# Startup loads split by semaphore in the front phase, and first-chunk decay work regrouped in the Mamba prologue

A Trainium2 kernel in raw Bass, reviewed for correctness before it was run.

## The reference

~~~python
import numpy as np
import jax
import jax.numpy as jnp
def _softmax(x, axis=-1):
    return jax.nn.softmax(x, axis=axis)
def _gelu(x):
    return jax.nn.gelu(x, approximate=True)
def _silu(x):
    return jax.nn.silu(x)
def _sigmoid(x):
    return jax.nn.sigmoid(x)
def _layernorm(x, axis=-1, eps=1e-05):
    m = jnp.mean(x, axis=axis, keepdims=True)
    v = jnp.var(x, axis=axis, keepdims=True)
    return (x - m) / jnp.sqrt(v + eps)
def _scatter_add(tgt, idx, src, axis=0):
    return tgt.at[idx].add(src)
def _segment_sum(src, seg, n):
    return jax.ops.segment_sum(src, seg, n)
kernel_name = 'mk_prb_d1_jaxref_r4_476f96'
def setup_inputs(seed: int=0):
    np.random.seed(seed)
    _w = jnp.asarray
    def _L0_attn_setup():
        import jax, jax.numpy as jnp
        import numpy as np
        D_MODEL = 512
        D_STATE = 128
        D_CONV = 4
        EXPAND = 2
        HEADDIM = 64
        NGROUPS = 1
        CHUNK = 64
        D_INNER = EXPAND * D_MODEL
        NHEADS = D_INNER // HEADDIM
        HG = NHEADS // NGROUPS
        CONV_DIM = D_INNER + 2 * NGROUPS * D_STATE
        D_IN_PROJ = 2 * D_INNER + 2 * NGROUPS * D_STATE + NHEADS
        BATCH = 2
        SEQLEN = 512
        EPS = 1e-05
        def _mamba2(u, in_proj_w, conv_w, conv_b, dt_bias, A_log, D_skip, norm_w, out_proj_w):
            b, l, _ = u.shape
            nc = l // CHUNK
            zxbcdt = u @ in_proj_w.T
            z = zxbcdt[..., :D_INNER]
            xBC = zxbcdt[..., D_INNER:D_INNER + CONV_DIM]
            dt = jax.nn.softplus(zxbcdt[..., D_INNER + CONV_DIM:] + dt_bias)
            xp = jnp.pad(xBC, ((0, 0), (D_CONV - 1, 0), (0, 0)))
            conv = conv_b + sum((conv_w[:, k] * xp[:, k:k + l, :] for k in range(D_CONV)))
            xBC = jax.nn.silu(conv)
            x = xBC[..., :D_INNER].reshape(b, l, NHEADS, HEADDIM)
            Bm = xBC[..., D_INNER:D_INNER + NGROUPS * D_STATE].reshape(b, l, NGROUPS, D_STATE)
            Cm = xBC[..., D_INNER + NGROUPS * D_STATE:].reshape(b, l, NGROUPS, D_STATE)
            A = -jnp.exp(A_log)
            xc = x.reshape(b, nc, CHUNK, NGROUPS, HG, HEADDIM)
            dtc = dt.reshape(b, nc, CHUNK, NGROUPS, HG)
            Bc = Bm.reshape(b, nc, CHUNK, NGROUPS, D_STATE)
            Cc = Cm.reshape(b, nc, CHUNK, NGROUPS, D_STATE)
            dA = jnp.transpose(dtc * A.reshape(NGROUPS, HG), (0, 3, 4, 1, 2))
            dA_cs = jnp.cumsum(dA, axis=-1)
            seg = dA_cs[..., :, None] - dA_cs[..., None, :]
            tri = jnp.tril(jnp.ones((CHUNK, CHUNK), bool))
            Lmat = jnp.where(tri, jnp.exp(seg), 0.0)
            xdt = xc * dtc[..., None]
            CB = jnp.einsum('bclgn,bcsgn->bcgls', Cc, Bc)
            Y_diag = jnp.einsum('bcgls,bgHcls,bcsgHp->bclgHp', CB, Lmat, xdt)
            decay_states = jnp.exp(dA_cs[..., -1:] - dA_cs)
            states = jnp.einsum('bcsgn,bgHcs,bcsgHp->bcgHpn', Bc, decay_states, xdt)
            chunk_decay = jnp.exp(dA_cs[..., -1])
            def step(carry, inp):
                st, dec = inp
                return (carry * dec[..., None, None] + st, carry)
            _, prev = jax.lax.scan(step, jnp.zeros_like(states[:, 0]), (jnp.moveaxis(states, 1, 0), jnp.moveaxis(chunk_decay, -1, 0)))
            prev = jnp.moveaxis(prev, 0, 1)
            Y_off = jnp.einsum('bclgn,bcgHpn,bgHcl->bclgHp', Cc, prev, jnp.exp(dA_cs))
            y = (Y_diag + Y_off).reshape(b, l, NHEADS, HEADDIM) + x * D_skip[None, None, :, None]
            y = y.reshape(b, l, D_INNER)
            y = y * jax.nn.silu(z)
            yg = y.reshape(b, l, NGROUPS, D_INNER // NGROUPS)
            yg = yg * jax.lax.rsqrt(jnp.mean(yg * yg, axis=-1, keepdims=True) + EPS)
            y = yg.reshape(b, l, D_INNER) * norm_w
            return y @ out_proj_w.T
        ks = jax.random.split(jax.random.key(seed), 8)
        u = jax.random.normal(ks[0], (BATCH, SEQLEN, D_MODEL), jnp.float32)
        in_proj_w = jax.random.normal(ks[1], (D_IN_PROJ, D_MODEL), jnp.float32) * D_MODEL ** (-0.5)
        conv_w = jax.random.normal(ks[2], (CONV_DIM, D_CONV), jnp.float32) * D_CONV ** (-0.5)
        conv_b = jax.random.normal(ks[3], (CONV_DIM,), jnp.float32) * 0.1
        dt = jnp.exp(jax.random.uniform(ks[4], (NHEADS,), jnp.float32) * (np.float32(np.log(0.1)) - np.float32(np.log(0.001))) + np.float32(np.log(0.001)))
        dt = jnp.clip(dt, 0.0001, None)
        dt_bias = dt + jnp.log(-jnp.expm1(-dt))
        A_log = jnp.log(jax.random.uniform(ks[5], (NHEADS,), jnp.float32, minval=1.0, maxval=16.0))
        D_skip = jnp.ones((NHEADS,), jnp.float32)
        norm_w = jnp.ones((D_INNER,), jnp.float32)
        out_proj_w = jax.random.normal(ks[6], (D_MODEL, D_INNER), jnp.float32) * D_INNER ** (-0.5)
        return dict(u=u, in_proj_w=in_proj_w, conv_w=conv_w, conv_b=conv_b, dt_bias=dt_bias, A_log=A_log, D_skip=D_skip, norm_w=norm_w, out_proj_w=out_proj_w)
    _L0_attn_in = _L0_attn_setup()
    def _L0_ffn_setup():
        import jax, jax.numpy as jnp
        import numpy as np
        TOP_K = 2
        def moe_forward(x, w_gate_router, w_gate_proj, w_up_proj, w_down_proj):
            E = w_gate_router.shape[0]
            scores = jnp.einsum('bsd,ed->bse', x, w_gate_router)
            topk_scores, topk_idx = jax.lax.top_k(scores, TOP_K)
            topk_probs = jax.nn.softmax(topk_scores, axis=-1)
            weights = jnp.sum(topk_probs[..., None] * jax.nn.one_hot(topk_idx, E, dtype=x.dtype), axis=-2)
            gate = jnp.einsum('bsd,efd->bsef', x, w_gate_proj)
            up = jnp.einsum('bsd,efd->bsef', x, w_up_proj)
            hidden = jax.nn.silu(gate) * up
            out = jnp.einsum('bsef,edf,bse->bsd', hidden, w_down_proj, weights)
            return out
        key = jax.random.key(seed)
        k1, k2, k3, k4, k5 = jax.random.split(key, 5)
        B, S, D, E, F = (2, 256, 512, 8, 192)
        scale_in = 1.0 / np.sqrt(D)
        scale_ff = 1.0 / np.sqrt(F)
        return {'x': jax.random.normal(k1, (B, S, D), dtype=jnp.float32), 'w_gate_router': jax.random.normal(k2, (E, D), dtype=jnp.float32) * scale_in, 'w_gate_proj': jax.random.normal(k3, (E, F, D), dtype=jnp.float32) * scale_in, 'w_up_proj': jax.random.normal(k4, (E, F, D), dtype=jnp.float32) * scale_in, 'w_down_proj': jax.random.normal(k5, (E, D, F), dtype=jnp.float32) * scale_ff}
    _L0_ffn_in = _L0_ffn_setup()
    _d = {'L0_attn_u': _L0_attn_in['u'], 'L0_attn_in_proj_w': _L0_attn_in['in_proj_w'], 'L0_attn_conv_w': _L0_attn_in['conv_w'], 'L0_attn_conv_b': _L0_attn_in['conv_b'], 'L0_attn_dt_bias': _L0_attn_in['dt_bias'], 'L0_attn_A_log': _L0_attn_in['A_log'], 'L0_attn_D_skip': _L0_attn_in['D_skip'], 'L0_attn_norm_w': _L0_attn_in['norm_w'], 'L0_attn_out_proj_w': _L0_attn_in['out_proj_w'], 'L0_ffn_w_gate_router': _L0_ffn_in['w_gate_router'], 'L0_ffn_w_gate_proj': _L0_ffn_in['w_gate_proj'], 'L0_ffn_w_up_proj': _L0_ffn_in['w_up_proj'], 'L0_ffn_w_down_proj': _L0_ffn_in['w_down_proj']}
    _x0 = _d['L0_attn_u']
    _d['L0_attn_u'] = jax.random.normal(jax.random.fold_in(jax.random.key(seed), 1), (1, 2048, 512), dtype=_x0.dtype)
    del _x0
    return _d
def reference(L0_attn_u, L0_attn_in_proj_w, L0_attn_conv_w, L0_attn_conv_b, L0_attn_dt_bias, L0_attn_A_log, L0_attn_D_skip, L0_attn_norm_w, L0_attn_out_proj_w, L0_ffn_w_gate_router, L0_ffn_w_gate_proj, L0_ffn_w_up_proj, L0_ffn_w_down_proj):
    def _L0_attn_ref(u, in_proj_w, conv_w, conv_b, dt_bias, A_log, D_skip, norm_w, out_proj_w):
        import jax, jax.numpy as jnp
        import numpy as np
        D_MODEL = 512
        D_STATE = 128
        D_CONV = 4
        EXPAND = 2
        HEADDIM = 64
        NGROUPS = 1
        CHUNK = 64
        D_INNER = EXPAND * D_MODEL
        NHEADS = D_INNER // HEADDIM
        HG = NHEADS // NGROUPS
        CONV_DIM = D_INNER + 2 * NGROUPS * D_STATE
        D_IN_PROJ = 2 * D_INNER + 2 * NGROUPS * D_STATE + NHEADS
        BATCH = 2
        SEQLEN = 512
        EPS = 1e-05
        def _mamba2(u, in_proj_w, conv_w, conv_b, dt_bias, A_log, D_skip, norm_w, out_proj_w):
            b, l, _ = u.shape
            nc = l // CHUNK
            zxbcdt = u @ in_proj_w.T
            z = zxbcdt[..., :D_INNER]
            xBC = zxbcdt[..., D_INNER:D_INNER + CONV_DIM]
            dt = jax.nn.softplus(zxbcdt[..., D_INNER + CONV_DIM:] + dt_bias)
            xp = jnp.pad(xBC, ((0, 0), (D_CONV - 1, 0), (0, 0)))
            conv = conv_b + sum((conv_w[:, k] * xp[:, k:k + l, :] for k in range(D_CONV)))
            xBC = jax.nn.silu(conv)
            x = xBC[..., :D_INNER].reshape(b, l, NHEADS, HEADDIM)
            Bm = xBC[..., D_INNER:D_INNER + NGROUPS * D_STATE].reshape(b, l, NGROUPS, D_STATE)
            Cm = xBC[..., D_INNER + NGROUPS * D_STATE:].reshape(b, l, NGROUPS, D_STATE)
            A = -jnp.exp(A_log)
            xc = x.reshape(b, nc, CHUNK, NGROUPS, HG, HEADDIM)
            dtc = dt.reshape(b, nc, CHUNK, NGROUPS, HG)
            Bc = Bm.reshape(b, nc, CHUNK, NGROUPS, D_STATE)
            Cc = Cm.reshape(b, nc, CHUNK, NGROUPS, D_STATE)
            dA = jnp.transpose(dtc * A.reshape(NGROUPS, HG), (0, 3, 4, 1, 2))
            dA_cs = jnp.cumsum(dA, axis=-1)
            seg = dA_cs[..., :, None] - dA_cs[..., None, :]
            tri = jnp.tril(jnp.ones((CHUNK, CHUNK), bool))
            Lmat = jnp.where(tri, jnp.exp(seg), 0.0)
            xdt = xc * dtc[..., None]
            CB = jnp.einsum('bclgn,bcsgn->bcgls', Cc, Bc)
            Y_diag = jnp.einsum('bcgls,bgHcls,bcsgHp->bclgHp', CB, Lmat, xdt)
            decay_states = jnp.exp(dA_cs[..., -1:] - dA_cs)
            states = jnp.einsum('bcsgn,bgHcs,bcsgHp->bcgHpn', Bc, decay_states, xdt)
            chunk_decay = jnp.exp(dA_cs[..., -1])
            def step(carry, inp):
                st, dec = inp
                return (carry * dec[..., None, None] + st, carry)
            _, prev = jax.lax.scan(step, jnp.zeros_like(states[:, 0]), (jnp.moveaxis(states, 1, 0), jnp.moveaxis(chunk_decay, -1, 0)))
            prev = jnp.moveaxis(prev, 0, 1)
            Y_off = jnp.einsum('bclgn,bcgHpn,bgHcl->bclgHp', Cc, prev, jnp.exp(dA_cs))
            y = (Y_diag + Y_off).reshape(b, l, NHEADS, HEADDIM) + x * D_skip[None, None, :, None]
            y = y.reshape(b, l, D_INNER)
            y = y * jax.nn.silu(z)
            yg = y.reshape(b, l, NGROUPS, D_INNER // NGROUPS)
            yg = yg * jax.lax.rsqrt(jnp.mean(yg * yg, axis=-1, keepdims=True) + EPS)
            y = yg.reshape(b, l, D_INNER) * norm_w
            return y @ out_proj_w.T
        return _mamba2(u, in_proj_w, conv_w, conv_b, dt_bias, A_log, D_skip, norm_w, out_proj_w)
    def _L0_ffn_ref(x, w_gate_router, w_gate_proj, w_up_proj, w_down_proj):
        import jax, jax.numpy as jnp
        import numpy as np
        TOP_K = 2
        def moe_forward(x, w_gate_router, w_gate_proj, w_up_proj, w_down_proj):
            E = w_gate_router.shape[0]
            scores = jnp.einsum('bsd,ed->bse', x, w_gate_router)
            topk_scores, topk_idx = jax.lax.top_k(scores, TOP_K)
            topk_probs = jax.nn.softmax(topk_scores, axis=-1)
            weights = jnp.sum(topk_probs[..., None] * jax.nn.one_hot(topk_idx, E, dtype=x.dtype), axis=-2)
            gate = jnp.einsum('bsd,efd->bsef', x, w_gate_proj)
            up = jnp.einsum('bsd,efd->bsef', x, w_up_proj)
            hidden = jax.nn.silu(gate) * up
            out = jnp.einsum('bsef,edf,bse->bsd', hidden, w_down_proj, weights)
            return out
        return moe_forward(x, w_gate_router, w_gate_proj, w_up_proj, w_down_proj)
    x = L0_attn_u
    xn = _layernorm(x, axis=-1)
    x = x + _L0_attn_ref(xn, L0_attn_in_proj_w, L0_attn_conv_w, L0_attn_conv_b, L0_attn_dt_bias, L0_attn_A_log, L0_attn_D_skip, L0_attn_norm_w, L0_attn_out_proj_w) + _L0_ffn_ref(xn, L0_ffn_w_gate_router, L0_ffn_w_gate_proj, L0_ffn_w_up_proj, L0_ffn_w_down_proj)
    return x
_drawn_inputs = setup_inputs
def setup_inputs(seed=0):
    import zlib
    import numpy as np
    out = dict(_drawn_inputs(seed))
    spreads = {'L0_attn_D_skip': (1.0, 0.2), 'L0_attn_norm_w': (1.0, 0.2)}
    factors = {}
    for name, (base, spread) in spreads.items():
        noise = np.random.default_rng([zlib.crc32(name.encode()), seed]).standard_normal(out[name].shape)
        drawn = base * np.exp(spread * noise) if base else spread * noise
        out[name] = jnp.asarray(drawn.astype(out[name].dtype))
    for name, factor in factors.items():
        out[name] = (out[name] * factor).astype(out[name].dtype)
    return out
~~~

## The kernel before

This version passed the check below.

Parts that the change does not touch are left out, as marked.

~~~python
from contextlib import ExitStack
import concourse.bass as bass
from concourse import mybir
ALU = mybir.AluOpType
ACT = mybir.ActivationFunctionType
AX = mybir.AxisListType
F32 = mybir.dt.float32
F32R = mybir.dt.float32r
BF16 = mybir.dt.bfloat16
U32 = mybir.dt.uint32
I32 = mybir.dt.int32
P = 128
TOKENS, D = 2048, 512
KD = D // P
INNER, STATE, HEADS, HD, TAPS = 1024, 128, 16, 64, 4
XB = INNER // P
CB = XB + 2
E, F = 8, 192
FH = F // 2
T = TOKENS // P
G = T // 2
GT = 2 * P
C = HEADS + E
J = 2 * T + E - 1
SIZES = {F32: 4, F32R: 4, BF16: 2, U32: 4, I32: 4}
ROW = {}
for _name, _n in (("rank", E), ("full", T), ("before", E * E), ("tile", J), ("iota", P), ("tok_tile", 2 * T)):
    ROW[_name] = slice(sum(s.stop - s.start for s in ROW.values()), sum(s.stop - s.start for s in ROW.values()) + _n)
ROW_N = max(s.stop for s in ROW.values())
EPS = 1e-5
BIG = 1.0e30
# ... lines 32 to 41 left out
def block(nc, x, w_in, w_dtr, w_out, conv_w, conv_b, dt_bias, a_log, d_skip, norm_w,
          w_gu, w_down, ident_in, tri_in, stri_in, row_in, part_in, out):
    ctx = ExitStack()
    with ctx:
        def sem(name):
            return ctx.enter_context(nc.semaphore(name))
        def dram(name, shape):
            return nc.dram_tensor(name, shape, F32, kind="Internal").ap()
# ... lines 50 to 56 left out
        lasting = Area(nc, start, top)
        ident = lasting("ident", [P, P])
        tri = lasting("tri", [P, P])
        cs_tok = lasting("cs_tok", [P, T, HEADS])
# ... lines 61 to 79 left out
        with nc.Block() as engines:
            front_parts = front(nc, Area(nc, lasting.at, top - weights_size), sem, x, w_dtr, dt_bias, a_log,
                                w_gu, w_down, ident_in, tri_in, stri_in, row_in, part_in, xn_d, xt_d, cs_d,
                                ident, tri, cs_tok, dt_tok, slot_u, prob, idx, eidx, packed, guh, gul, dh, dl, odd_stage, front_done)
            expert_parts = experts(nc, Area(nc, lasting.at + PRE * slice_size, top - weights_size), sem, w_in, win_stage, stage_in,
                                   xn_d, y_d, ident, idx, eidx, packed, guh, gul, dh, dl, front_done)
            mamba_parts = mamba(nc, Area(nc, lasting.at, top), win_stage, stage_in, ended, experts.y_out, sem, x,
                                w_in, w_out, conv_w, conv_b, d_skip, norm_w, xt_d, cs_d, y_d, ident, tri, cs_tok,
                                dt_tok, slot_u, prob, out)
            for name in ("sync", "gpsimd", "scalar", "vector", "tensor"):
# ... lines 90 to 97 left out
PRE = 2
CR = 1
# ... lines 100 to 117 left out
def front(nc, area, sem, x, w_dtr_in, dt_bias, a_log, w_gu, w_down, ident_in, tri_in, stri_in, row_in, part_in,
          xn_d, xt_d, cs_d, ident, tri, cs_tok, dt_tok, slot_u, prob, idx, eidx, packed, guh, gul, dh, dl,
          odd_stage, front_done):
    with ExitStack() as ctx:
        sb = area
        def pb(name, shape):
            return ctx.enter_context(nc.psum_tensor(name, shape, F32))
# ... lines 125 to 135 left out
        bias_bc = sb("bias_bc", [P, HEADS])
        alog_bc = sb("alog_bc", [P, HEADS])
        a_bc = sb("a_bc", [P, HEADS])
        over = Area(nc, area.at, area.end)
        xin = [sb(f"xin{i}", [P, 2, D]) for i in range(2)]
        xt = [sb(f"xt{i}", [P, KD, GT]) for i in range(2)]
        gur, dr = [sb("gur0", [P, KD, 2 * F]), odd_stage[0]], [sb("dr0", [FH, 2, D]), odd_stage[1]]
# ... lines 143 to 145 left out
        cst_rows = over("cst_rows", [HEADS, T, P])
        ones_b = over("ones_b", [P, P], BF16)
        earlier = over("earlier", [P, T, E], BF16)
        sums = [over(f"sums{i}", [P, T, E], BF16) for i in range(2)]
        stri_b = over("stri_b", [P, P], BF16)
        picks = over("picks", [P, T, E], BF16)
        tot = over("tot", [P, E])
        gt = over("gt", [P, E, T])
        tiles = over("tiles", [P, E])
        base = over("base", [P, E])
        end = over("end", [P, E])
        slots = over("slots", [P, 2, T])
        hi_u = over("hi_u", [P, 2 * T], U32)
        lo_u = over("lo_u", [P, 2 * T], U32)
        hi_f = over("hi_f", [P, 2 * T])
        lo_f = over("lo_f", [P, 2 * T])
        in_tile = over("in_tile", [P, 2 * T, J], BF16)
        who = over("who", [P, 2 * T, 2 * J], BF16)
        place = over("place", [P, 2 * T, P], BF16)
        tokf = over("tokf", [P, J])
        ecmp = over("ecmp", [1, J, E])
        ef = over("ef", [1, J + 1])
        pf = over("pf", [1, (J - 3) // 2])
        pt = [pb(f"pt{i}", [P, KD, P]) for i in range(2)]
        pr = pb("pr", [C, GT])
        prt = pb("prt", [P, 2, C])
        pcs = pb("pcs", [P, T, HEADS])
        pct = pb("pct", [HEADS, 4, P])
        ppos = pb("ppos", [P, T, E])
        ptot = pb("ptot", [P, 128])
        ptok = ptot
        consts_in = sem("consts_in")
        x_in = [sem(f"x_in{i}") for i in range(2)]
        w_in = [sem(f"ew_in{i}") for i in range(2)]
        w_hi = sem("ew_hi")
        gu_lo = sem("gu_lo")
        d_lo = sem("d_lo")
        mv_done = sem("mv_done")
        rstd_done = sem("rstd_done")
        xn_done = sem("xn_done")
        xn_out = sem("xn_out")
        tr_done = sem("tr_done")
        xt_done = sem("xt_done")
        xt_out = [sem(f"xt_out{i}") for i in range(2)]
        r_done = sem("r_done")
        rt_done = sem("rt_done")
        rtr_done = sem("rtr_done")
        rr_done = sem("rr_done")
        st_chain = sem("st_chain")
        a_done = sem("a_done")
        nh_done = sem("nh_done")
        e1, e2 = sem("e1"), sem("e2")
        b1, b2 = sem("b1"), sem("b2")
        rows_stored = sem("rows_stored")
        idx_done = sem("idx_done")
        picks_done = sem("picks_done")
        pos_done = sem("pos_done")
        who_done = sem("who_done")
        tok_done = sem("tok_done")
        decay_done = sem("decay_done")
        cs_ready = sem("cs_ready")
        cs_copied = sem("cs_copied")
        ct_done = sem("ct_done")
        ct_copied = sem("ct_copied")
        cs_out = sem("cs_out")
        route_sem, time_sem = sem("route"), sem("time")
        NQ = T // 2
        assert NQ == E
        xr = x.rearrange("(q t p) d -> q p t d", p=P, t=2)
        xnr = xn_d.rearrange("(q t p) d -> q p t d", p=P, t=2)
        def sync(sp):
            sp.dma_start(xin[0][:, :, :], xr[0]).then_inc(x_in[0], 16)
            sp.dma_start(ident[:, :], ident_in).then_inc(consts_in, 16)
            sp.dma_start(wr[:, :, :], w_dtr_in).then_inc(consts_in, 16)
            sp.dma_start(row[:, :], row_in.broadcast_to([P, ROW_N])).then_inc(consts_in, 16)
            sp.dma_start(bias_bc[:, :], dt_bias.broadcast_to([P, HEADS])).then_inc(consts_in, 16)
            sp.dma_start(alog_bc[:, :], a_log.broadcast_to([P, HEADS])).then_inc(consts_in, 16)
            sp.dma_start(tri[:, :], tri_in).then_inc(consts_in, 16)
            sp.dma_start(stri[:, :], stri_in).then_inc(consts_in, 16)
            sp.dma_start(part[:, :], part_in).then_inc(consts_in, 16)
            sp.dma_start(xin[1][:, :, :], xr[1]).then_inc(x_in[1], 16)
            def body(q, par):
                sp.wait_ge(xn_done, q + 1)
                sp.dma_start(xnr[q], xin[par][:, :, :]).then_inc(xn_out, 16)
                sp.wait_ge(xt_done, q * 2 + 2)
                sp.dma_start(xt_d[q], xt[par][:, :, :]).then_inc(xt_out[par], 16)
                if not static(q, NQ - 2, NQ - 1):
                    sp.wait_ge(xn_out, q * 16 + 16)
                    sp.dma_start(xin[par][:, :, :], xr[q + 2]).then_inc(x_in[par], 16)
            body(0, 0)
            body(1, 1)
            with sp.Fori(0, (NQ - 4) // 2) as i:
                body(i * 2 + 2, 0)
                body(i * 2 + 3, 1)
            body(NQ - 2, 0)
            body(NQ - 1, 1)
            for i in range(2):
                sp.wait_ge(xt_out[i], 16 * (NQ // 2) + i * 16)
            sp.wait_ge(xn_out, 16 * NQ)
            sp.sem_inc(rows_stored, 1)
            sp.wait_ge(ct_copied, 4)
            sp.dma_start(cs_d.rearrange("t h l -> h t l"), cst_rows[:, :, :]).then_inc(cs_out, 16)
            sp.wait_ge(cs_out, 16)
        def gpsimd(pool):
            pool.memset(nhalf[:, :], -0.5).then_inc(nh_done, 1)
            pool.wait_ge(nh_done, 1)
            for i in range(2):
                pool.dma_start(gur[i][:, :, :], w_gu[i]).then_inc(w_in[i], 16)
                pool.dma_start(dr[i][:, :, :], w_down[i]).then_inc(w_in[i], 16)
            def body(q, par, r):
                pool.wait_ge(mv_done, q + 1)
                pool.tensor_tensor(rstd[:, :], veps[:, :], nhalf[:, :], ALU.pow).then_inc(rstd_done, 1)
                if not static(q, 0, NQ - 1):
                    pool.wait_ge(gu_lo, q)
                    pool.dma_start(gur[1 - par][:, :, :], w_gu[q + 1]).then_inc(w_in[1 - par], 16)
                    pool.wait_ge(d_lo, q)
                    pool.dma_start(dr[1 - par][:, :, :], w_down[q + 1]).then_inc(w_in[1 - par], 16)
                pool.wait_ge(w_hi, q * 2 + 2)
                pool.tensor_tensor(dl[:, bass.ds(q, 1), :, :].rearrange("p e k n -> p (e k) n"), dr[par][:, :, :],
                                  dh[:, bass.ds(q, 1), :, :].rearrange("p e k n -> p (e k) n").bitcast(F32),
                                  ALU.subtract).then_inc(d_lo, 1)
            by_twos(pool, NQ, body)
        def scalar(act):
            act.wait_ge(consts_in, 16 * 8)
            act.activation(a_bc[:, :], alog_bc[:, :], ACT.Exp).then_inc(a_done, 1)
            def body(q, par, r):
                act.wait_ge(w_in[par], r * 32 + 32)
                act.copy(guh[:, bass.ds(q, 1), :, :].rearrange("p e k n -> p (e k) n"), gur[par][:, :, :]
                         ).then_inc(w_hi, 1)
                act.copy(dh[:, bass.ds(q, 1), :, :].rearrange("p e k n -> p (e k) n"), dr[par][:, :, :]
                         ).then_inc(w_hi, 1)
                if not static(q, 0):
                    act.wait_ge(r_done, q - 1 + CR)
                    act.wait_ge(xt_out[par], r * 16 + par * 16)
                for j in range(2):
                    act.wait_ge(tr_done, q * 2 + j + 1)
                    act.copy(xt[par][:, :, j * P:(j + 1) * P], pt[j][:, :, :]).then_inc(xt_done, 1)
            by_twos(act, NQ, body)
            act.wait_ge(b1, 1)
            act.activation(big[1][:, :, :], big[1][:, :, :], ACT.Exp).then_inc(e1, 1)
            act.wait_ge(b2, 1)
            act.activation(t1[2][:, :], t1[2][:, :], ACT.Exp).then_inc(e2, 1)
            act.wait_ge(cs_ready, 1)
            act.copy(cs_tok[:, :, :], pcs[:, :, :]).then_inc(cs_copied, 1)
            for k in range(4):
                act.wait_ge(ct_done, k + 1)
                act.copy(cst_rows[:, 4 * k:4 * k + 4, :], pct[:, :, :]).then_inc(ct_copied, 1)
        def vector(dve):
            dve.sem_inc(xt_out[1], 16)
            def statistics(q, par, r):
                dve.wait_ge(x_in[par], r * 16 + 16)
                for j in range(2):
                    dve.bn_stats(stats[par][:, j, :], xin[par][:, j, :]).then_inc(st_chain, 1)
                at = q * 6 + 2
                dve.wait_ge(st_chain, at)
                even, odd = stats[par][:, :, 1], stats[par][:, :, 4]
                dve.tensor_tensor(mv[:, :, 0], even, odd, ALU.add).then_inc(st_chain, 1)
                dve.tensor_tensor(mv[:, :, 1], even, odd, ALU.subtract).then_inc(st_chain, 1)
                dve.tensor_tensor(veps[:, :], stats[par][:, :, 2], stats[par][:, :, 5], ALU.add).then_inc(st_chain, 1)
                dve.wait_ge(st_chain, at + 3)
                dve.tensor_scalar(mv[:, :, 0], mv[:, :, 0], 0.5, None, ALU.mult)
                dve.scalar_tensor_tensor(out=mv[:, :, 1], in0=mv[:, :, 1], scalar=0.25, in1=mv[:, :, 1],
                                         op0=ALU.mult, op1=ALU.mult)
                dve.tensor_scalar(veps[:, :], veps[:, :], 1.0 / D, EPS, ALU.mult, ALU.add).then_inc(st_chain, 1)
                dve.wait_ge(st_chain, at + 4)
                dve.tensor_tensor(veps[:, :], veps[:, :], mv[:, :, 1], ALU.add).then_inc(mv_done, 1)
            def projected(q):
                dve.wait_ge(r_done, q + 1 + CR)
                dve.tensor_copy(rt[:, :], pr[:, :]).then_inc(rt_done, 1)
                dve.wait_ge(rtr_done, q + 1)
                dve.tensor_copy(rr[:, bass.ds(q * 2, 2), :], prt[:, :, :]).then_inc(rr_done, 1)
            def body(q, par, r):
                dve.wait_ge(rstd_done, q + 1)
                for j in range(2):
                    ins = dve.tensor_scalar(xin[par][:, j, :], xin[par][:, j, :], mv[:, j, 0:1], rstd[:, j:j + 1],
                                            ALU.subtract, ALU.mult)
                ins.then_inc(xn_done, 1)
# ... lines 323 to 426 left out
            route.step(dve.tensor_tensor(gt[:, :, :], tot[:, :].unsqueeze(2).broadcast_to([P, E, T]),
                                         row[:, ROW["full"]].unsqueeze(1).broadcast_to([P, E, T]), ALU.is_gt))
            dve.wait_ge(a_done, 1)
            time.after()
            dve.scalar_tensor_tensor(out=s[:, :, :], in0=dt_tok[:, :, :], scalar=-1.0,
                                     in1=a_bc[:, :].unsqueeze(1).broadcast_to([P, T, HEADS]),
                                     op0=ALU.mult, op1=ALU.mult).then_inc(decay_done, 1)
            dve.wait_ge(e2, 1)
# ... lines 435 to 473 left out
            low, high = slice(0, (J - 3) // 2), slice(1, (J - 1) // 2)
            time.step(dve.scalar_tensor_tensor(out=pf[:, :], in0=by_step[:, 1, high], scalar=float(E),
                                               in1=by_step[:, 0, high], op0=ALU.mult, op1=ALU.add))
            route.after()
            route.step(dve.tensor_copy(hi_f[:, :], hi_u[:, :]))
            route.step(dve.tensor_copy(lo_f[:, :], lo_u[:, :]))
            time.after()
            time.step(dve.scalar_tensor_tensor(out=pf[:, :], in0=pf[:, :], scalar=float(E),
                                               in1=by_step[:, 1, low], op0=ALU.mult, op1=ALU.add))
            route.after()
            n2 = 2 * T
            route.step(dve.tensor_tensor(in_tile[:, :, :], hi_f[:, :].unsqueeze(2).broadcast_to([P, n2, J]),
                                         row[:, ROW["tile"]].unsqueeze(1).broadcast_to([P, n2, J]), ALU.is_equal))
            dve.tensor_tensor(place[:, :, :], lo_f[:, :].unsqueeze(2).broadcast_to([P, n2, P]),
                              row[:, ROW["iota"]].unsqueeze(1).broadcast_to([P, n2, P]), ALU.is_equal)
            time.after()
            time.step(dve.scalar_tensor_tensor(out=pf[:, :], in0=pf[:, :], scalar=float(E),
                                               in1=by_step[:, 0, low], op0=ALU.mult, op1=ALU.add))
            route.after()
            dve.tensor_tensor(who[:, :, 0:J], in_tile[:, :, :],
                              row[:, ROW["tok_tile"]].unsqueeze(2).broadcast_to([P, n2, J]), ALU.mult)
            dve.tensor_scalar(who[:, :, J:2 * J], in_tile[:, :, :], part[:, 0:1], None, ALU.mult).then_inc(who_done, 1)
            time.after()
            dve.tensor_copy(packed[:, :], pf[:, :])
            dve.wait_ge(tok_done, 1)
            route.step(dve.tensor_scalar(tokf[:, :], ptok[:, 0:J], float(P), None, ALU.mult))
            route.after()
            route.step(dve.tensor_tensor(tokf[:, :], tokf[:, :], ptok[:, J:2 * J], ALU.add))
            route.after()
            dve.tensor_copy(idx[:, :], tokf[:, :]).then_inc(idx_done, 1)
        def tensor(pe):
            pe.wait_ge(consts_in, 16 * 8)
            pe.sem_inc(r_done, CR)
            def project(q, par):
                pe.wait_ge(xt_done, q * 2 + 2)
                if not static(q, 0):
                    pe.wait_ge(rt_done, q)
                for k in range(KD):
                    mm = pe.matmul(pr[:, :], wr[:, k, :], xt[par][:, k, :], start=k == 0, stop=k == KD - 1)
                mm.then_inc(r_done, 1)
                pe.wait_ge(rt_done, q + 1)
                if not static(q, 0):
                    pe.wait_ge(rr_done, q)
                pe.matmul(prt[:, 0, :], rt[:, 0:P], ident[0:C, 0:C], start=True, stop=True)
                pe.transpose(prt[:, 1, :], rt[:, P:2 * P], ident[0:C, 0:C]).then_inc(rtr_done, 1)
            def body(q, par, r):
                pe.wait_ge(xn_done, q + 1)
                for j in range(2):
                    if not static(q, 0):
                        pe.wait_ge(xt_done, q * 2 + j - 1)
                    for k in range(KD):
                        tr = pe.transpose(pt[j][:, k, :], xin[par][:, j, k * P:(k + 1) * P], ident[:, :])
                    tr.then_inc(tr_done, 1)
                if not static(q, 0):
                    project(q - 1, 1 - par)
            by_twos(pe, NQ, body)
            project(NQ - 1, 1)
            def decay_rows(k):
                if k:
                    pe.wait_ge(ct_copied, k)
                for j in range(4):
                    tr = pe.transpose(pct[:, j, :], cs_tok[:, 4 * k + j, :], ident[:, :])
                tr.then_inc(ct_done, 1)
            pe.wait_ge(picks_done, 1)
            pe.matmul(ppos[:, :, :].rearrange("p t e -> p (t e)"), stri_b[:, :],
                      picks[:, :, :].rearrange("p t e -> p (t e)"), start=True, stop=False)
            pe.matmul(ppos[:, :, :].rearrange("p t e -> p (t e)"), ones_b[:, :],
# ... lines 541 to 556 left out
def experts(nc, area, sem, w_in, win_stage, stage_in, xn_d, y_d, ident, idx, eidx, packed, guh, gul, dh, dl, front_done):
    with ExitStack() as ctx:
        sb = area
        def pb(name, shape):
            return ctx.enter_context(nc.psum_tensor(name, shape, F32))
# ... lines 562 to 666 left out
        def tensor(pe):
# ... lines 668 to 670 left out
            def turn(j, par, r):
# ... lines 672 to 674 left out
                for k in range(KD):
                    tr = pe.transpose(px[par][:, k, :], xg[par][:, k * P:(k + 1) * P], ident[:, :])
                tr.then_inc(xtr, 1)
            def of(ww, e, k):
# ... lines 679 to 698 left out
            def turn_hidden(j, par):
                pe.wait_ge(h_done, j + 3)
                pe.wait_ge(h_lo, j + 1)
                for k in range(2):
                    tr = pe.transpose(ph[par][:, k, :], h[:, k * FH:(k + 1) * FH], ident[:, :])
                tr.then_inc(htr, 1)
            def expert_of(j):
                return pe.value_load(eidx[0:1, bass.ds(j, 1)], min_val=0, max_val=E - 1)
            def body(j, par, r):
                if static(j, 0):
                    following = expert_of(1)
                elif static(j, J - 2):
                    before, following = expert_of(j - 1), expert_of(j + 1)
                elif static(j, J - 1):
                    before = expert_of(j - 1)
                elif par == 1:
                    both[:] = [pe.value_load(packed[0:1, bass.ds(r, 1)], min_val=0, max_val=E ** 4 - 1)]
                    before, following = both[0] & (E - 1), (both[0] >> 6) & (E - 1)
                else:
                    before, following = (both[0] >> 3) & (E - 1), (both[0] >> 9) & (E - 1)
                if not static(j, J - 2, J - 1):
# ... lines 720 to 734 left out
def mamba(nc, area, wraw, stage_in, ended, y_out, sem, x, w_in, w_out_in, conv_w_in, conv_b_in, d_skip_in, norm_w_in,
          xt_d, cs_d, y_d, ident, tri, cs_tok, dt_tok, slot_u, prob, out):
    NX, NZ = CB // 2, XB // 2
    PAIRS = ((True, 0), (True, 1), (True, 2), (False, 0), (True, 3), (True, 4), (False, 1), (False, 2), (False, 3))
    NP = len(PAIRS)
    assert NP == NX + NZ
    TAKEN = ((0, 1, 2, 3), (4, 5, 6, 7, 8))
    with ExitStack() as ctx:
        sb = area
        def pb(name, shape):
            return ctx.enter_context(nc.psum_tensor(name, shape, F32))
# ... lines 746 to 748 left out
        HALO = TAPS - 1
# ... lines 750 to 851 left out
        FIRST = 6 * P
        out_t = out.rearrange("(t p) d -> t p d", p=P)
        x_t = x.rearrange("(t p) d -> t p d", p=P)
        OWN = 4
        def columns(n):
            convolved, i = PAIRS[n]
            at = (2 * i + (0 if convolved else CB)) * P
            return slice(at, at + 2 * P)
        def split_weights(eng, n, done):
# ... lines 861 to 865 left out
        def sync(sp):
# ... lines 867 to 892 left out
            def body(g, par):
                for c in range(2):
# ... lines 895 to 898 left out
                    if c == 0 and not static(g, G - 2, G - 1):
                        sp.wait_ge(in_full, g * NP + NP + CR)
                        load_x(g + 2, par)
                    elif c == 0 and static(g, G - 2):
                        sp.wait_ge(in_full, g * NP + NP + CR)
                        sp.sem_inc(xg_in[par], 16)
# ... lines 905 to 986 left out
        def stage_act(act, g, n, par):
            convolved, i = PAIRS[n]
            act.wait_ge(in_full, g * NP + n + 1 + CR)
            if convolved:
# ... lines 991 to 996 left out
                for b in (2 * i, 2 * i + 1):
                    act.activation(xs[par][:, b, :], raw[:, b, 0:GT], ACT.Identity, bias=conv_b[:, b:b + 1],
                                   scale=conv_w[:, b, 0:1]).then_inc(tap, 1)
            else:
                act.activation(zs[par][:, 2 * i:2 * i + 2, :], pi[n % 2][:, :, :], ACT.Tanh, scale=0.5
                               ).then_inc(tz_done, 1)
# ... lines 1003 to 1008 left out
        def stage_dve(dve, g, n, par):
            convolved, i = PAIRS[n]
            if convolved:
                for k in range(1, TAPS):
                    for b in (2 * i, 2 * i + 1):
                        if k == 1:
                            dve.wait_ge(tap, g * CB + b + 1)
                        else:
                            dve.wait_ge(ctap, g * (3 * CB) + 6 * i + 2 * (k - 1) + (b - 2 * i) - 1 + CR)
                        dve.scalar_tensor_tensor(out=xs[par][:, b, :], in0=raw[:, b, k:k + GT],
                                                 scalar=conv_w[:, b, k:k + 1], in1=xs[par][:, b, :],
                                                 op0=ALU.mult, op1=ALU.add).then_inc(ctap, 1)
            else:
                dve.wait_ge(tz_done, g * NZ + i + 1)
                zz = zs[par][:, 2 * i:2 * i + 2, :]
# ... lines 1024 to 1026 left out
            if n and convolved:
                dve.wait_ge(txd, g * NX + i + 1)
                xx = xs[par][:, 2 * i:2 * i + 2, :]
                dve.scalar_tensor_tensor(out=xx, in0=tx[i % 2][:, :, :], scalar=1.0, in1=xx, op0=ALU.add,
                                         op1=ALU.mult).then_inc(xs_done, 1)
        def split_act(act, g, par, r):
            act.wait_ge(xg_in[par], r * 16 + 16)
            act.copy(xh[par][:, :, :], xl[par][:, :, :].bitcast(F32)).then_inc(xh_done, 1)
# ... lines 1035 to 1038 left out
        def stage_pe(pe, g, n, par):
# ... lines 1040 to 1042 left out
            if n >= 2:
                conv2, i2 = PAIRS[n - 2]
                if conv2:
                    pe.wait_ge(inx_free, g * NX + i2 + 1 + CR)
                else:
                    pe.wait_ge(inz_free, g * NZ + i2 + 1 + CR)
            elif not static(g, 0):
                pe.wait_ge(inz_free, g * NZ - n + CR)
            for h in range(2):
                at = (2 * i + h + (0 if convolved else CB)) * P
                k3 = 0
                for ww, xx in ((wh, xh[par]), (wl, xh[par]), (wh, xl[par])):
# ... lines 1055 to 1058 left out
        def scalar(act):
# ... lines 1060 to 1064 left out
            def high(n):
                act.wait_ge(w_in_s[0 if columns(n).stop <= FIRST else 1], 16)
                act.copy(wh[:, :, columns(n)], wraw[:, :, columns(n)]).then_inc(w_hi, 1)
            split_act(act, 0, 0, 0)
            for n in range(NP):
                high(n)
            act.wait_ge(prep, 5)
            def decay_factors(t, c):
                act.wait_ge(dsub, t + 1)
                if not static(t, 0):
                    act.wait_ge(cdec, t - 1 + CR)
                act.activation(dec[c][:, :], dec[c][:, :], ACT.Exp)
                act.activation(cd[c][:, :], m[c][:, :, P - 1], ACT.Exp).then_inc(dec_done, 1)
                act.wait_ge(dec_done, t + 1 + CR)
            def kernel_part(t, c, part, parts):
                for h in range(HEADS * part // parts, HEADS * (part + 1) // parts):
                    act.activation(m[c][:, h, :], m[c][:, h, :], ACT.Relu, bias=cst[c][:, h:h + 1],
                                   scale=-1.0).then_inc(seg, 1)
                if part == parts - 1:
                    act.wait_ge(seg, t * HEADS + HEADS)
                    act.activation(m[c][:, :, :], m[c][:, :, :], ACT.Exp, scale=-1.0).then_inc(me, 1)
            def square(t):
                act.wait_ge(ss, t + CR)
                if static(t, T - 1):
                    for half in range(2):
                        act.wait_ge(last_gate, half + 1)
                        ins = act.activation(ysq[:, 4 * half:4 * half + 4, :], y[:, 4 * half:4 * half + 4, :],
                                             ACT.Square)
                    ins.then_inc(ysqd, 1)
                    return
                act.wait_ge(ygate, t + 1 + CR)
                act.activation(ysq[:, :, :], y[:, :, :], ACT.Square).then_inc(ysqd, 1)
            for n in range(NP):
                stage_act(act, 0, n, 0)
                if n == 4:
                    decay_factors(0, 0)
                elif n == 8:
                    split_act(act, 1, 1, 0)
                if n > 4:
                    kernel_part(0, 0, n - 5, 4)
            def body(g, par, r):
                for c in range(2):
                    t = g * 2 + c
                    taken = TAKEN[c] if not static(g, G - 1) else ()
                    more = not static(t, T - 1)
                    act.wait_ge(btr, t + 1)
                    act.wait_ge(st, t + CR)
                    act.copy(btok[:, :], pk[:, 0, :]).then_inc(btok_done, 1)
                    for n in taken[:1]:
                        stage_act(act, g + 1, n, 1 - par)
                    act.wait_ge(e2_in, t * 32 + 32)
                    act.activation(e2[:, :, :], e2[:, :, :], ACT.Exp).then_inc(e2_done, 1)
                    if more:
                        decay_factors(t + 1, 1 - c)
                        kernel_part(t + 1, 1 - c, 0, 4)
                    if not static(t, 0):
                        square(t - 1)
                    for n in taken[1:2]:
                        stage_act(act, g + 1, n, 1 - par)
                    if more:
                        kernel_part(t + 1, 1 - c, 1, 4)
                        kernel_part(t + 1, 1 - c, 2, 4)
                    for n in taken[2:3]:
                        stage_act(act, g + 1, n, 1 - par)
                    if more:
                        kernel_part(t + 1, 1 - c, 3, 4)
                    if c == 1 and taken:
                        split_act(act, g + 2, par, r + 1)
                    for n in taken[3:]:
                        stage_act(act, g + 1, n, 1 - par)
            by_twos(act, G, body)
            square(T - 1)
        def vector(dve):
            for s in (inz_free, xs_done, xdt_done, cbm_done, m_done, ye, yd, cadd, var_done, o_done, ctap, res_done):
                dve.sem_inc(s, CR)
            dve.sem_inc(o_out, 16)
            for name in ("tensor", "scalar", "gpsimd"):
                dve.wait_ge(ended[name], 1)
            split_dve(dve, 0, 0)
            for n in range(OWN):
                split_weights(dve, n, w_lo[0])
            dve.memset(ones[:, :], 1.0).then_inc(prep, 1)
            dve.memset(carry[:, :, :, :], 0.0).then_inc(prep, 1)
            for i in range(2):
                dve.wait_ge(y_out[i], 16 * ((J + 1 - i) // 2) + 16)
            dve.memset(raw[:, :, GT:GT + HALO], 0.0).then_inc(prep, 1)
            dve.wait_ge(c_in, 64)
            dve.tensor_scalar(conv_w[:, :, :], conv_w[:, :, :], 0.5, None, ALU.mult).then_inc(prep, 1)
            dve.tensor_scalar(conv_b[:, :], conv_b[:, :], 0.5, None, ALU.mult).then_inc(prep, 1)
            def decay_differences(t, g, c):
                dve.wait_ge(bc_in[c], g * 16 + 16)
                if not static(t, 0):
                    dve.wait_ge(me, t - 1 + CR)
                    dve.wait_ge(xdd_done, t - 1 + CR)
                dve.tensor_copy(cst[c][:, :], cs_tok[:, bass.ds(t, 1), :].rearrange("p t h -> p (t h)")
                                ).then_inc(cst_done, 1)
                dve.wait_ge(cst_done, t + 1)
                dve.tensor_tensor(dec[c][:, :], m[c][:, :, P - 1], cst[c][:, :], ALU.subtract).then_inc(dsub, 1)
            for n in range(NP):
                stage_dve(dve, 0, n, 0)
                if n == 4:
                    decay_differences(0, 0, 0)
            split_dve(dve, 1, 1)
            def body(g, par):
                for c in range(2):
                    t = g * 2 + c
                    tok = slice(c * P, (c + 1) * P)
                    first = static(t, 0)
                    taken = TAKEN[c] if not static(g, G - 1) else ()
                    def decayed(half):
                        blocks = slice(4 * half, 4 * half + 4)
                        dve.wait_ge(yoff, t * 2 + half + 1 + CR)
                        dve.wait_ge(e2_done, t + 1 + CR)
                        dve.tensor_tensor(e2[:, blocks, :], py[0][:, :, :], e2[:, blocks, :], ALU.mult).then_inc(ye, 1)
                    def own(half):
                        dve.wait_ge(ydiag, t * 2 + half + 1 + CR)
                        if half == 0:
                            dve.wait_ge(op, t + CR)
                            dve.wait_ge(ysqd, t + CR)
                        for b in range(4 * half, 4 * half + 4):
                            ins = dve.scalar_tensor_tensor(
                                out=y[:, b, :], in0=xs[par][:, b, tok], scalar=d_skip[:, b:b + 1],
                                in1=py[1][:, b - 4 * half, :], op0=ALU.mult, op1=ALU.add)
                        ins.then_inc(yd, 1)
                        if static(t, T - 1):
                            blocks = slice(4 * half, 4 * half + 4)
                            dve.wait_ge(yd, t * 2 + half + 1 + CR)
                            dve.wait_ge(ye, t * 2 + half + 1 + CR)
                            dve.tensor_tensor(y[:, blocks, :], y[:, blocks, :], e2[:, blocks, :], ALU.add
                                              ).then_inc(last_add, 1)
                            dve.wait_ge(last_add, half + 1)
                            dve.tensor_tensor(y[:, blocks, :], y[:, blocks, :], zs[par][:, blocks, tok], ALU.mult
# ... lines 1197 to 1273 left out
        def tensor(pe):
# ... lines 1275 to 1278 left out
            for n in range(NP):
                if n < OWN:
                    pe.wait_ge(w_lo[0], n + 1)
                else:
                    pe.wait_ge(w_lo[1], n + 1 - OWN)
                stage_pe(pe, 0, n, 0)
# ... lines 1285 to 1300 left out
            def body(g, par):
                for c in range(2):
                    t = g * 2 + c
                    tok = slice(c * P, (c + 1) * P)
                    taken = TAKEN[c] if not static(g, G - 1) else ()
                    def stage(n):
                        for k in taken[n:n + 1]:
# ... lines 1308 to 1324 left out
                    pe.wait_ge(cbm_done, t + CR)
                    pe.transpose(pk[:, 0, :], xs[par][:, XB, tok], ident[:, :]).then_inc(btr, 1)
                    pe.wait_ge(cadd, t * 2 + CR)
                    for half in range(2):
                        for b in range(4):
                            tr = pe.transpose(pxb[half][:, b, :], xs[par][:, 4 * half + b, tok], ident[:, :])
                        tr.then_inc(xtr, 1)
                    stage(0)
# ... lines 1333 to 1361 left out
def kernel(**inputs):
# ... lines 1363 to 1378 left out
    row[0, ROW["tok_tile"]] = np.tile(np.arange(T), 2)
    gu = np.concatenate([a["L0_ffn_w_gate_proj"], a["L0_ffn_w_up_proj"]], axis=1)
    arrays = {
# ... lines 1382 to 1392 left out
        "w_down": np.ascontiguousarray(a["L0_ffn_w_down_proj"].transpose(0, 2, 1).reshape(E, 2, FH, D)
                                       .transpose(0, 2, 1, 3)),
        "ident_in": np.eye(P, dtype=np.float32),
        "tri_in": np.triu(np.ones((P, P), np.float32)),
        "stri_in": np.triu(np.ones((P, P), np.float32), 1),
# ... lines 1398 to 1401 left out
    args = [nc.dram_tensor(f"in_{n}", v.shape, F32, kind="ExternalInput").ap() for n, v in arrays.items()]
    args.append(nc.dram_tensor("out", (TOKENS, D), F32, kind="ExternalOutput").ap())
# ... lines 1404 to 1407 left out
~~~

## The change

The change shortens two startups. In the front phase the identity matrix gets its own semaphore and the second x tile is loaded ahead of the other constants, so normalising, transposing and weight splitting can start early. The constants are waited for only where they are first needed: the first projection on the tensor engine and the exponential of `alog_bc`, now after the scalar engine's loop. In the Mamba prologue the first chunk's decay factors move from stage 6's predecessor slot at 4 to stage 6, and its kernel matrix is computed in one run after all projection stages.

~~~diff
--- before.py
+++ after.py
@@ -173,8 +173,9 @@
         pct = pb("pct", [HEADS, 4, P])
         ppos = pb("ppos", [P, T, E])
         ptot = pb("ptot", [P, 128])
         ptok = ptot
+        ident_loaded = sem("ident_loaded")
         consts_in = sem("consts_in")
         x_in = [sem(f"x_in{i}") for i in range(2)]
         w_in = [sem(f"ew_in{i}") for i in range(2)]
         w_hi = sem("ew_hi")
@@ -214,17 +215,17 @@
         xr = x.rearrange("(q t p) d -> q p t d", p=P, t=2)
         xnr = xn_d.rearrange("(q t p) d -> q p t d", p=P, t=2)
         def sync(sp):
             sp.dma_start(xin[0][:, :, :], xr[0]).then_inc(x_in[0], 16)
-            sp.dma_start(ident[:, :], ident_in).then_inc(consts_in, 16)
+            sp.dma_start(ident[:, :], ident_in).then_inc(ident_loaded, 16)
+            sp.dma_start(xin[1][:, :, :], xr[1]).then_inc(x_in[1], 16)
             sp.dma_start(wr[:, :, :], w_dtr_in).then_inc(consts_in, 16)
             sp.dma_start(row[:, :], row_in.broadcast_to([P, ROW_N])).then_inc(consts_in, 16)
             sp.dma_start(bias_bc[:, :], dt_bias.broadcast_to([P, HEADS])).then_inc(consts_in, 16)
             sp.dma_start(alog_bc[:, :], a_log.broadcast_to([P, HEADS])).then_inc(consts_in, 16)
             sp.dma_start(tri[:, :], tri_in).then_inc(consts_in, 16)
             sp.dma_start(stri[:, :], stri_in).then_inc(consts_in, 16)
             sp.dma_start(part[:, :], part_in).then_inc(consts_in, 16)
-            sp.dma_start(xin[1][:, :, :], xr[1]).then_inc(x_in[1], 16)
             def body(q, par):
                 sp.wait_ge(xn_done, q + 1)
                 sp.dma_start(xnr[q], xin[par][:, :, :]).then_inc(xn_out, 16)
                 sp.wait_ge(xt_done, q * 2 + 2)
@@ -265,10 +266,8 @@
                                   dh[:, bass.ds(q, 1), :, :].rearrange("p e k n -> p (e k) n").bitcast(F32),
                                   ALU.subtract).then_inc(d_lo, 1)
             by_twos(pool, NQ, body)
         def scalar(act):
-            act.wait_ge(consts_in, 16 * 8)
-            act.activation(a_bc[:, :], alog_bc[:, :], ACT.Exp).then_inc(a_done, 1)
             def body(q, par, r):
                 act.wait_ge(w_in[par], r * 32 + 32)
                 act.copy(guh[:, bass.ds(q, 1), :, :].rearrange("p e k n -> p (e k) n"), gur[par][:, :, :]
                          ).then_inc(w_hi, 1)
@@ -280,8 +279,10 @@
                 for j in range(2):
                     act.wait_ge(tr_done, q * 2 + j + 1)
                     act.copy(xt[par][:, :, j * P:(j + 1) * P], pt[j][:, :, :]).then_inc(xt_done, 1)
             by_twos(act, NQ, body)
+            act.wait_ge(consts_in, 16 * 7)
+            act.activation(a_bc[:, :], alog_bc[:, :], ACT.Exp).then_inc(a_done, 1)
             act.wait_ge(b1, 1)
             act.activation(big[1][:, :, :], big[1][:, :, :], ACT.Exp).then_inc(e1, 1)
             act.wait_ge(b2, 1)
             act.activation(t1[2][:, :], t1[2][:, :], ACT.Exp).then_inc(e2, 1)
@@ -501,13 +502,15 @@
             route.step(dve.tensor_tensor(tokf[:, :], tokf[:, :], ptok[:, J:2 * J], ALU.add))
             route.after()
             dve.tensor_copy(idx[:, :], tokf[:, :]).then_inc(idx_done, 1)
         def tensor(pe):
-            pe.wait_ge(consts_in, 16 * 8)
+            pe.wait_ge(ident_loaded, 16)
             pe.sem_inc(r_done, CR)
             def project(q, par):
                 pe.wait_ge(xt_done, q * 2 + 2)
-                if not static(q, 0):
+                if static(q, 0):
+                    pe.wait_ge(consts_in, 16 * 7)
+                else:
                     pe.wait_ge(rt_done, q)
                 for k in range(KD):
                     mm = pe.matmul(pr[:, :], wr[:, k, :], xt[par][:, k, :], start=k == 0, stop=k == KD - 1)
                 mm.then_inc(r_done, 1)
@@ -1095,14 +1098,12 @@
                 act.wait_ge(ygate, t + 1 + CR)
                 act.activation(ysq[:, :, :], y[:, :, :], ACT.Square).then_inc(ysqd, 1)
             for n in range(NP):
                 stage_act(act, 0, n, 0)
-                if n == 4:
+                if n == 6:
                     decay_factors(0, 0)
-                elif n == 8:
-                    split_act(act, 1, 1, 0)
-                if n > 4:
-                    kernel_part(0, 0, n - 5, 4)
+            split_act(act, 1, 1, 0)
+            kernel_part(0, 0, 0, 1)
             def body(g, par, r):
                 for c in range(2):
                     t = g * 2 + c
                     taken = TAKEN[c] if not static(g, G - 1) else ()
@@ -1161,9 +1162,9 @@
                 dve.wait_ge(cst_done, t + 1)
                 dve.tensor_tensor(dec[c][:, :], m[c][:, :, P - 1], cst[c][:, :], ALU.subtract).then_inc(dsub, 1)
             for n in range(NP):
                 stage_dve(dve, 0, n, 0)
-                if n == 4:
+                if n == 6:
                     decay_differences(0, 0, 0)
             split_dve(dve, 1, 1)
             def body(g, par):
                 for c in range(2):
~~~

## The check

The check is the build for the chip, then a run in the instruction-level simulator with its race detector on. The run must end, and the outputs must be finite and agree with the reference within bounds. The ways it can end:

A. it passes
B. a data race: two accesses to the same memory (SBUF, PSUM or DRAM) that nothing orders, a PSUM bank conflict among them
C. a semaphore race: a wait that different increments can meet, or an increment or clear that is not ordered with a wait and can change what the wait sees
D. deadlock or hang: instructions wait on each other for ever, whether the build finds the cycle, the simulator stops, or the run times out
E. NaN or inf turns up in an output or on the way
F. wrong values: finite, but they differ from the reference by more than the check allows
G. a read of memory that was never written or still holds another tile's data, or an access out of bounds
H. the build refuses the kernel: no space, an operand or instruction that the hardware rules do not allow, or a check of the builder such as low-precision accumulation
I. the chip stops the program with an error

## The review, before the run

**Counts.** `consts_in` now receives seven DMAs (wr, row, bias_bc, alog_bc, tri, stri, part), so it ends at 112. Both new waits ask for 16 * 7 = 112. `ident_loaded` gets 16 and PE waits for 16 before any transpose. These are safe.

**xin[1] load moved up.** It has its own buffer and semaphore `x_in[1]`, and `statistics` still waits for it. Safe.

**a_bc moved behind the scalar loop.** `alog_bc` and `a_bc` are allocated before `over` starts at `area.at`, so the overlay does not cover them. DVE still has `dve.wait_ge(a_done, 1)`. Act's loop needs nothing that DVE does after that wait, so there is no cycle. Safe.

**Mamba prologue.**
- Act issues stage 6's tanh before `decay_factors(0, 0)` waits on `dsub`. DVE reaches `decay_differences(0, 0, 0)` after its own stage 6, so the two sides match and do not cycle.
- `kernel_part(0, 0, 0, 1)` covers heads 0 to 15, increments `seg` 16 times, waits for 16 and increments `me` once. The totals are the same as with four parts.
- The relu that overwrites `m[0]` still follows `act.wait_ge(dec_done, t + 1 + CR)`, so the read for `cd` is finished.
- `split_act(act, 1, 1, 0)` still precedes DVE's need for `xh_done`.

**Least trust: the consts wait inside `project`.** PE and act used to wait for all constants at the start. PE's wait is now emitted only under `if static(q, 0)`, so some call must pass a Python integer 0.

`project` is called as `project(q - 1, 1 - par)` from the body and as `project(NQ - 1, 1)` after it. The body skips the call at static q = 0. Project 0 therefore comes from body trip q = 1, and the question is whether `by_twos` unrolls trip 1.

Its text is not shown, but its users show its shape:
- The expert body loads `packed` at odd `j` and reuses the register at the following even `j`. `packed` has (J - 3) // 2 = 18 entries, and entry k holds experts 2k to 2k + 3. Those are loop pairs (1,2) to (35,36), with 0, 37 and 38 peeled.
- In Mamba, sync does `sp.sem_inc(xg_in[par], 16)` at G - 2 with no load, so that act's `split_act(act, g + 2, ...)` can run there. Act evidently cannot skip trip G - 2, while `static(g, G - 1)` does hold. For n = 8 this gives 0, then pairs (1,2), (3,4), (5,6), then 7.
- The front credits `sem_inc(xt_out[1], 16)` and `sem_inc(r_done, CR)` serve trip q = 1, which a static trip could have skipped.

So trip 1 runs with q = 2i + 1, and `project` receives a loop expression equal to 2i. `static` is false, and the else branch waits `rt_done >= 0` on the first pass. The peeled last calls pass 6 and 7. No `consts_in` wait is emitted on PE at all. The old `if not static(q, 0)` could be dead there without harm; the new branch cannot.

No other path orders the load of `wr` before `pe.matmul(pr[:, :], wr[:, k, :], ...)`:
- `xt_done` comes from act, which now waits for constants only after its loop.
- `xn_done` comes from DVE through pool, and neither waits for constants.
- Sharing the sync queue with other DMAs does not order completion. The Trainium skill's DMA: Bandwidth & Descriptors page says only the full completion semaphore shows that data has landed.

DVE's later reads of `bias_bc`, `row` and `stri` may have relied on the same PE or act waits, so those before `a_done` may lose their ordering too.

In simulated time `wr` has probably landed, because act first waits for the large expert weights before producing `xt`. The values would then be right, with no unwritten read. The race detector should still report the DMA write of `wr` against the PE read. The remaining doubt is the unseen text of `by_twos`: if it unrolls trip 1, everything closes.

A 0.20, B 0.70, C 0.02, D 0.03, E 0.01, F 0.01, G 0.02, H 0.01, I 0.00

Forecast: B.

## The result

The version failed with a data race.

~~~text
RaceCondition: Single-core race (core 0)
READ(wr_75) without proper synchronization with prior op WRITE(wr_75) that updates consts_in to 16, but this READ only waited on consts_in >= 0. The prior op is SDMA packets on HWDGE queue of SP (qSPDynamicHW) engines 0,1,2,3,4,5,6,7,8,9,10,11,12,13,14,15 (#3 on engine 0).
Prior Instruction I-194 :  SP DMACopy out=[dt.float32@wr_75_set:[[96, 128], [1, 96]]] in=[dt.float32@in_w_dtr_set:[[96, 128], [1, 96]]] queue=qSPDynamicHW mode=Copy oob_is_err=True cce_op=AluOpType.bypass single_packet=False ant_dge_precooked=True  update:S[consts_in]+=16
Current Instruction I-3527 :  PE Matmult wait:S[rt_done]>=R[PE_tmp_3500] out=[dt.float32@pr_set:[[256, 24], [1, 256]]] in=[dt.float32@xt0_83_set:[[1024, 128], [1, 256]], dt.float32@wr_75_set:[[96, 128], [1, 24]]] start_tensor_calc=True stop_tensor_calc=False tile_size=(128, 32) tile_position=(0, 0) 
~~~

## The repair

A later version passed the same check. Against the failing version:

~~~diff
--- before.py
+++ after.py
@@ -501,39 +501,39 @@
             route.after()
             route.step(dve.tensor_tensor(tokf[:, :], tokf[:, :], ptok[:, J:2 * J], ALU.add))
             route.after()
             dve.tensor_copy(idx[:, :], tokf[:, :]).then_inc(idx_done, 1)
         def tensor(pe):
             pe.wait_ge(ident_loaded, 16)
             pe.sem_inc(r_done, CR)
             def project(q, par):
                 pe.wait_ge(xt_done, q * 2 + 2)
-                if static(q, 0):
-                    pe.wait_ge(consts_in, 16 * 7)
-                else:
+                if not static(q, 0):
                     pe.wait_ge(rt_done, q)
                 for k in range(KD):
                     mm = pe.matmul(pr[:, :], wr[:, k, :], xt[par][:, k, :], start=k == 0, stop=k == KD - 1)
                 mm.then_inc(r_done, 1)
                 pe.wait_ge(rt_done, q + 1)
                 if not static(q, 0):
                     pe.wait_ge(rr_done, q)
                 pe.matmul(prt[:, 0, :], rt[:, 0:P], ident[0:C, 0:C], start=True, stop=True)
                 pe.transpose(prt[:, 1, :], rt[:, P:2 * P], ident[0:C, 0:C]).then_inc(rtr_done, 1)
             def body(q, par, r):
                 pe.wait_ge(xn_done, q + 1)
                 for j in range(2):
                     if not static(q, 0):
                         pe.wait_ge(xt_done, q * 2 + j - 1)
                     for k in range(KD):
                         tr = pe.transpose(pt[j][:, k, :], xin[par][:, j, k * P:(k + 1) * P], ident[:, :])
                     tr.then_inc(tr_done, 1)
-                if not static(q, 0):
+                if static(q, 0):
+                    pe.wait_ge(consts_in, 16 * 7)
+                else:
                     project(q - 1, 1 - par)
             by_twos(pe, NQ, body)
             project(NQ - 1, 1)
             def decay_rows(k):
                 if k:
                     pe.wait_ge(ct_copied, k)
                 for j in range(4):
                     tr = pe.transpose(pct[:, j, :], cs_tok[:, 4 * k + j, :], ident[:, :])
                 tr.then_inc(ct_done, 1)
~~~

## Which parts matter

Each of these was run through the same check:

- only the part of the repair at lines 510 to 512 (from `if static(q, 0):`) of the failing version: failed with a data race, as before
- only the part of the repair at lines 530 to 530 (from `if not static(q, 0):`) of the failing version: passed the check

## Why

**The fault.** Before the change, PE opened with `pe.wait_ge(consts_in, 16 * 8)`, which covered every later read of a constant on that engine. The change replaced it with `pe.wait_ge(ident_loaded, 16)`. The wait for the remaining constants moved into `project`, under `if static(q, 0): pe.wait_ge(consts_in, 16 * 7)`.

That branch is chosen while the kernel is built, and `project` never receives a static 0. In `body`, the call sits under `if not static(q, 0):` as `project(q - 1, 1 - par)`. The peeled trip 0 therefore skips it, and the first call comes from a trip inside the hardware loop. There `q - 1` is a loop expression: it equals zero on the first pass at run time, but it is not static. The only other call is `project(NQ - 1, 1)`, whose argument is 7. PE therefore gets no wait on `consts_in` before its projections.

**The message.** The reported Matmult carries `wait:S[rt_done]>=R[PE_tmp_3500]`. That is the `else` branch, with a register as the threshold, so the instruction belongs to the loop. It reads `xt0`, the buffer for `1 - par = 0`, and has `start_tensor_calc=True`, so it is the `k == 0` matmul of a `project` called from the odd-parity body.

The prior write is the `wr` DMA, the first of the seven on `consts_in`, which brings the semaphore to 16. The checker found that the read "only waited on consts_in >= 0". The read does wait for `xt_done`, but act raises that, and act's own `consts_in` wait was moved after its loop. No chain through another engine supplies the missing order.

**The repair.** The part at line 530 turns the skip into `if static(q, 0): pe.wait_ge(consts_in, 16 * 7)`, with `else: project(q - 1, 1 - par)`. Here `q` is the body's own index, which is static 0 on the peeled first trip. PE now waits after trip 0's transposes and before any projection. All seven DMAs sum to 112, and sync issues them before its own first wait, so the new wait cannot form a cycle.

This part alone passed the check. It is a cure: it orders the completed load before the read, and it keeps the early transposes.

The part at lines 510 to 512 only deletes the unreachable wait. Alone it failed as before, so it contributes nothing to the cure. The remaining hunks of the original change survive in the passing version unaltered: the early `xin[1]` load, the moved `a_bc` exponential and the regrouped Mamba prologue.

**Not settled.** The report names the first race only. Whether DVE's reads of `bias_bc`, `row` or `stri` were also unordered in the failing version is not shown. In the passing version nothing was reported for them. Whether the failing version would have computed right values is not shown either.

## On a chip

The ordering is missing on the chip as well: the Trainium skill's page DMA: Bandwidth & Descriptors says that only the full completion semaphore shows that a transfer has landed, and that sharing a queue does not order completions. If `wr` were late, the first projection would multiply by stale bytes and spoil the decay steps and the routing. By the code, act waits for expert weights before it raises `xt_done`, so `wr` may usually arrive in time, but nothing guarantees it and no chip run is shown.

## The review in hindsight

The forecast was right, and for the right reason. The deciding step was to list the callers of `project` and notice that "The body skips the call at static q = 0", so that a build-time test inside `project` is never met. The review then asked whether trip 1 is unrolled and inferred the shape of `by_twos` from its users, chiefly the `packed` register reuse across loop pairs and the credits given before the loops. The register threshold in the tool message bears this out.

It also observed that the older `if not static(q, 0)` "could be dead there without harm; the new branch cannot", which is exactly the trap in the edit.

One step went further than the printed code. The sentence on DVE's reads of `bias_bc`, `row` and `stri` losing their order concerns code that is mostly left out, and the run stopped at the `wr` read, so that claim stayed unproved. It did not affect the choice.

## What to carry to other kernels

When a wait moves from the head of an engine's program to a first use, list every call of the function that now holds it and check that the one that runs first takes the branch with the wait, ahead of every read that the old wait covered and that no other wait now orders, reads on other engines included. A test resolved at build time is false for a loop expression that merely equals zero on its first pass, so place a one-time wait in a trip that is certainly peeled and runs before the first read, or before the loop. Old code with the same test may show nothing wrong, because there the missed test only emits a wait that is trivially met, which does no harm. For a read of what a DMA wrote, that DMA's place in a queue is by itself no substitute for waiting on its full completion count.
